# Moving the last sixteen tiles' layer-norm statistics from the end of the gated scan into the second MLP stage

A Trainium2 kernel in raw Bass, reviewed for correctness before it was run.

## The reference

~~~python
import numpy as np
import jax
import jax.numpy as jnp
def _softmax(x, axis=-1):
    return jax.nn.softmax(x, axis=axis)
def _gelu(x):
    return jax.nn.gelu(x, approximate=True)
def _silu(x):
    return jax.nn.silu(x)
def _sigmoid(x):
    return jax.nn.sigmoid(x)
def _layernorm(x, axis=-1, eps=1e-05):
    m = jnp.mean(x, axis=axis, keepdims=True)
    v = jnp.var(x, axis=axis, keepdims=True)
    return (x - m) / jnp.sqrt(v + eps)
def _scatter_add(tgt, idx, src, axis=0):
    return tgt.at[idx].add(src)
def _segment_sum(src, seg, n):
    return jax.ops.segment_sum(src, seg, n)
kernel_name = 'mk_conv_seq_d2_conv_nhwc384_r2_1a9451'
def setup_inputs(seed: int=0):
    np.random.seed(seed)
    _w = jnp.asarray
    def _rec_inputs():
        import jax
        import jax.numpy as jnp
        _gk = jax.random.key(seed)
        x = -0.0004039 + 1 * jax.random.normal(jax.random.fold_in(_gk, 1), (8, 32, 32, 192), jnp.float32)
        return x
    x = _rec_inputs()
    def _L0_conv_setup():
        import jax, jax.numpy as jnp
        import numpy as np
        DIM = 192
        H = 32
        W = 32
        NB = 8
        BS = DIM // NB
        WF = W // 2 + 1
        EPS = 1e-05
        def _layernorm(x, g, b):
            mu = jnp.mean(x, axis=-1, keepdims=True)
            var = jnp.mean(jnp.square(x - mu), axis=-1, keepdims=True)
            return (x - mu) * jax.lax.rsqrt(var + EPS) * g + b
        key = jax.random.key(seed)
        ks = jax.random.split(key, 8)
        scale = 0.02
        x = jax.random.normal(ks[0], (8, H, W, DIM), dtype=jnp.float32)
        w1 = scale * jax.random.normal(ks[1], (H, WF, NB, BS, BS, 2), dtype=jnp.float32)
        b1 = scale * jax.random.normal(ks[2], (H, WF, NB, BS, 2), dtype=jnp.float32)
        norm1_w = jnp.ones((DIM,), jnp.float32)
        norm1_b = jnp.zeros((DIM,), jnp.float32)
        norm2_w = jnp.ones((DIM,), jnp.float32)
        norm2_b = jnp.zeros((DIM,), jnp.float32)
        lim1 = 1.0 / np.sqrt(DIM)
        lim2 = 1.0 / np.sqrt(4 * DIM)
        mlp_w1 = jax.random.uniform(ks[3], (DIM, 4 * DIM), jnp.float32, -lim1, lim1)
        mlp_b1 = jax.random.uniform(ks[4], (4 * DIM,), jnp.float32, -lim1, lim1)
        mlp_w2 = jax.random.uniform(ks[5], (4 * DIM, DIM), jnp.float32, -lim2, lim2)
        mlp_b2 = jax.random.uniform(ks[6], (DIM,), jnp.float32, -lim2, lim2)
        return {'x': x, 'w1': w1, 'b1': b1, 'norm1_w': norm1_w, 'norm1_b': norm1_b, 'norm2_w': norm2_w, 'norm2_b': norm2_b, 'mlp_w1': mlp_w1, 'mlp_b1': mlp_b1, 'mlp_w2': mlp_w2, 'mlp_b2': mlp_b2}
    _L0_conv_all = _L0_conv_setup()
    _L0_conv_in = {k: v for k, v in _L0_conv_all.items() if k in ('w1', 'b1', 'norm1_w', 'norm1_b', 'norm2_w', 'norm2_b', 'mlp_w1', 'mlp_b1', 'mlp_w2', 'mlp_b2')}
    del _L0_conv_all
    def _L1_conv_setup():
        import jax, jax.numpy as jnp
        import numpy as np
        B, H, W, C, T = (16, 32, 32, 192, 8)
        HID = int(4.0 * C)
        EPS = 1e-06
        def _ln(x, scale, bias):
            mu = jnp.mean(x, axis=-1, keepdims=True)
            var = jnp.mean(jnp.square(x - mu), axis=-1, keepdims=True)
            return (x - mu) * jax.lax.rsqrt(var + EPS) * scale + bias
        key = jax.random.key(seed)
        ks = jax.random.split(key, 8)
        w = lambda k, shape: jax.random.normal(k, shape, jnp.float32) * 0.02
        return {'x': jax.random.normal(ks[0], (B, H, W, C), jnp.float32), 'norm1_scale': jnp.ones((C,), jnp.float32), 'norm1_bias': jnp.zeros((C,), jnp.float32), 'Wu': w(ks[1], (C, C)), 'bu': jnp.zeros((C,), jnp.float32), 'Wg': w(ks[2], (C, C)), 'bg': jnp.zeros((C,), jnp.float32), 'A': w(ks[3], (C, C)), 'norm2_scale': jnp.ones((C,), jnp.float32), 'norm2_bias': jnp.zeros((C,), jnp.float32), 'mlp_w1': w(ks[4], (C, HID)), 'mlp_b1': jnp.zeros((HID,), jnp.float32), 'mlp_w2': w(ks[5], (HID, C)), 'mlp_b2': jnp.zeros((C,), jnp.float32)}
    _L1_conv_all = _L1_conv_setup()
    _L1_conv_in = {k: v for k, v in _L1_conv_all.items() if k in ('norm1_scale', 'norm1_bias', 'Wu', 'bu', 'Wg', 'bg', 'A', 'norm2_scale', 'norm2_bias', 'mlp_w1', 'mlp_b1', 'mlp_w2', 'mlp_b2')}
    del _L1_conv_all
    return {'x': x, 'L0_conv_w1': _L0_conv_in['w1'], 'L0_conv_b1': _L0_conv_in['b1'], 'L0_conv_norm1_w': _L0_conv_in['norm1_w'], 'L0_conv_norm1_b': _L0_conv_in['norm1_b'], 'L0_conv_norm2_w': _L0_conv_in['norm2_w'], 'L0_conv_norm2_b': _L0_conv_in['norm2_b'], 'L0_conv_mlp_w1': _L0_conv_in['mlp_w1'], 'L0_conv_mlp_b1': _L0_conv_in['mlp_b1'], 'L0_conv_mlp_w2': _L0_conv_in['mlp_w2'], 'L0_conv_mlp_b2': _L0_conv_in['mlp_b2'], 'L1_conv_norm1_scale': _L1_conv_in['norm1_scale'], 'L1_conv_norm1_bias': _L1_conv_in['norm1_bias'], 'L1_conv_Wu': _L1_conv_in['Wu'], 'L1_conv_bu': _L1_conv_in['bu'], 'L1_conv_Wg': _L1_conv_in['Wg'], 'L1_conv_bg': _L1_conv_in['bg'], 'L1_conv_A': _L1_conv_in['A'], 'L1_conv_norm2_scale': _L1_conv_in['norm2_scale'], 'L1_conv_norm2_bias': _L1_conv_in['norm2_bias'], 'L1_conv_mlp_w1': _L1_conv_in['mlp_w1'], 'L1_conv_mlp_b1': _L1_conv_in['mlp_b1'], 'L1_conv_mlp_w2': _L1_conv_in['mlp_w2'], 'L1_conv_mlp_b2': _L1_conv_in['mlp_b2']}
def reference(x, L0_conv_w1, L0_conv_b1, L0_conv_norm1_w, L0_conv_norm1_b, L0_conv_norm2_w, L0_conv_norm2_b, L0_conv_mlp_w1, L0_conv_mlp_b1, L0_conv_mlp_w2, L0_conv_mlp_b2, L1_conv_norm1_scale, L1_conv_norm1_bias, L1_conv_Wu, L1_conv_bu, L1_conv_Wg, L1_conv_bg, L1_conv_A, L1_conv_norm2_scale, L1_conv_norm2_bias, L1_conv_mlp_w1, L1_conv_mlp_b1, L1_conv_mlp_w2, L1_conv_mlp_b2):
    import jax
    import jax.numpy as jnp
    def _L0_conv_ref(x, w1, b1, norm1_w, norm1_b, norm2_w, norm2_b, mlp_w1, mlp_b1, mlp_w2, mlp_b2):
        import jax, jax.numpy as jnp
        import numpy as np
        DIM = 192
        H = 32
        W = 32
        NB = 8
        BS = DIM // NB
        WF = W // 2 + 1
        EPS = 1e-05
        def _layernorm(x, g, b):
            mu = jnp.mean(x, axis=-1, keepdims=True)
            var = jnp.mean(jnp.square(x - mu), axis=-1, keepdims=True)
            return (x - mu) * jax.lax.rsqrt(var + EPS) * g + b
        B, h, w, C = x.shape
        residual = x
        xn = _layernorm(x, norm1_w, norm1_b)
        xf = jnp.fft.rfft2(xn.astype(jnp.float32), axes=(1, 2), norm='ortho')
        xf = xf.reshape(B, h, w // 2 + 1, NB, BS)
        w1c = jax.lax.complex(w1[..., 0], w1[..., 1])
        b1c = jax.lax.complex(b1[..., 0], b1[..., 1])
        o1 = jnp.einsum('bhwni,hwnio->bhwno', xf, w1c) + b1c
        o1 = jax.lax.complex(jax.nn.relu(o1.real), jax.nn.relu(o1.imag))
        o1 = o1.reshape(B, h, w // 2 + 1, C)
        xs = jnp.fft.irfft2(o1, s=(h, w), axes=(1, 2), norm='ortho')
        xm = _layernorm(xs, norm2_w, norm2_b)
        hdn = jax.nn.gelu(xm @ mlp_w1 + mlp_b1, approximate=False)
        mlp_out = hdn @ mlp_w2 + mlp_b2
        return xs + residual + mlp_out
    def _L1_conv_ref(x, norm1_scale, norm1_bias, Wu, bu, Wg, bg, A, norm2_scale, norm2_bias, mlp_w1, mlp_b1, mlp_w2, mlp_b2):
        import jax, jax.numpy as jnp
        import numpy as np
        B, H, W, C, T = (16, 32, 32, 192, 8)
        HID = int(4.0 * C)
        EPS = 1e-06
        def _ln(x, scale, bias):
            mu = jnp.mean(x, axis=-1, keepdims=True)
            var = jnp.mean(jnp.square(x - mu), axis=-1, keepdims=True)
            return (x - mu) * jax.lax.rsqrt(var + EPS) * scale + bias
        xn = _ln(x, norm1_scale, norm1_bias)
        u = jnp.einsum('bhwc,cd->bhwd', xn, Wu) + bu
        g = jax.nn.sigmoid(jnp.einsum('bhwc,cd->bhwd', xn, Wg) + bg)
        def step(h, _):
            h = g * jnp.einsum('bhwc,cd->bhwd', h, A) + (1.0 - g) * u
            return (h, None)
        h_last, _ = jax.lax.scan(step, jnp.zeros_like(u), None, length=T)
        x = x + h_last
        xn2 = _ln(x, norm2_scale, norm2_bias)
        m = jax.nn.gelu(jnp.einsum('bhwc,cf->bhwf', xn2, mlp_w1) + mlp_b1)
        m = jnp.einsum('bhwf,fc->bhwc', m, mlp_w2) + mlp_b2
        return x + m
    def _gn(v, G=32, eps=1e-05):
        B_, H_, W_, C_ = v.shape
        g = v.reshape(B_, H_, W_, G, C_ // G)
        m = jnp.mean(g, axis=(1, 2, 4), keepdims=True)
        s = jnp.var(g, axis=(1, 2, 4), keepdims=True)
        return ((g - m) / jnp.sqrt(s + eps)).reshape(v.shape)
    def _ln_c(v, eps=1e-06):
        m = jnp.mean(v, axis=-1, keepdims=True)
        s = jnp.var(v, axis=-1, keepdims=True)
        return (v - m) / jnp.sqrt(s + eps)
    def _ln_t(v, eps=1e-05):
        m = jnp.mean(v, axis=-1, keepdims=True)
        s = jnp.var(v, axis=-1, keepdims=True)
        return (v - m) / jnp.sqrt(s + eps)
    def _to_tokens(v):
        B_, H_, W_, C_ = v.shape
        return v.reshape(B_, H_ * W_, C_)
    def _from_tokens(t, like):
        return t.reshape(like.shape)
    x = _L0_conv_ref(x, L0_conv_w1, L0_conv_b1, L0_conv_norm1_w, L0_conv_norm1_b, L0_conv_norm2_w, L0_conv_norm2_b, L0_conv_mlp_w1, L0_conv_mlp_b1, L0_conv_mlp_w2, L0_conv_mlp_b2)
    x = _L1_conv_ref(x, L1_conv_norm1_scale, L1_conv_norm1_bias, L1_conv_Wu, L1_conv_bu, L1_conv_Wg, L1_conv_bg, L1_conv_A, L1_conv_norm2_scale, L1_conv_norm2_bias, L1_conv_mlp_w1, L1_conv_mlp_b1, L1_conv_mlp_w2, L1_conv_mlp_b2)
    return x
_drawn_inputs = setup_inputs
def setup_inputs(seed=0):
    import zlib
    import numpy as np
    out = dict(_drawn_inputs(seed))
    spreads = {'L0_conv_norm1_w': (1.0, 0.2),
     'L0_conv_norm1_b': (0.0, 0.417),
     'L0_conv_norm2_w': (1.0, 0.2),
     'L0_conv_norm2_b': (0.0, 0.378),
     'L1_conv_norm1_scale': (1.0, 0.595),
     'L1_conv_norm1_bias': (0.0, 0.55),
     'L1_conv_bu': (0.0, 0.1),
     'L1_conv_bg': (0.0, 0.8),
     'L1_conv_norm2_scale': (1.0, 0.6),
     'L1_conv_norm2_bias': (0.0, 0.8),
     'L1_conv_mlp_b1': (0.0, 0.295),
     'L1_conv_mlp_b2': (0.0, 0.1)}
    factors = {'L0_conv_mlp_b1': 3.903, 'L0_conv_mlp_b2': 2.671, 'L1_conv_Wg': 2.778, 'L1_conv_A': 2.748}
    for name, (base, spread) in spreads.items():
        noise = np.random.default_rng([zlib.crc32(name.encode()), seed]).standard_normal(out[name].shape)
        drawn = base * np.exp(spread * noise) if base else spread * noise
        out[name] = jnp.asarray(drawn.astype(out[name].dtype))
    for name, factor in factors.items():
        out[name] = (out[name] * factor).astype(out[name].dtype)
    return out
~~~

## The kernel before

This version passed the check below.

Parts that the change does not touch are left out, as marked.

~~~python
import itertools
from contextlib import ExitStack
import numpy as np
import concourse.bass as bass
from concourse import mybir
F32 = mybir.dt.float32
F32R = mybir.dt.float32r
ALU = mybir.AluOpType
ACT = mybir.ActivationFunctionType
P = 128
B, H, W, C = 8, 32, 32, 192
WF = W // 2 + 1
NB, BS = 8, 24
HID = 4 * C
TOK = B * H * W
NT = TOK // P
TPB = NT // B
HH = P // W
HALF = C // 2
NH = NB // 2
NG = WF // 2
GT = 4
NGRP = NT // GT
LATE = 5 * TPB
GTOK = GT * P
MT = HID // P
C1 = C - P
STEPS = 8
# ... lines 29 to 63 left out
def held(nc, dve, scratch, sem, value):
    passed(dve, sem, value)
    nc.vector.memset(next(scratch), 0.0)
def rolled(eng, count, body, head=1, tail=2):
    for i in range(head):
        body(i)
# ... lines 70 to 73 left out
class Shared:
    def __init__(self, nc, ctx, t):
        sb = lambda name, shape, dt=F32: ctx.enter_context(nc.sbuf_tensor(name, shape, dt))
# ... lines 77 to 82 left out
        self.sem = lambda name: ctx.enter_context(nc.semaphore(name))
# ... lines 84 to 106 left out
    def weights(self, ctx):
        sb = lambda name, shape, dt=F32: ctx.enter_context(self.nc.sbuf_tensor(name, shape, dt))
# ... lines 109 to 148 left out
SCAN_W = UG11.stop
def build(nc, t, out):
    with ExitStack() as ctx:
        sh = Shared(nc, ctx, t)
        F1 = nc.dram_tensor("rows_spectrum", [W, H, B, C], F32, kind="Internal").ap()
        F2 = nc.dram_tensor("rows_mixed", [B, H, W, C], F32, kind="Internal").ap()
        fourier(nc, t, sh, F1, F2)
        sh.weights(ctx)
        with nc.sbuf_tensor("XS", [P, NT, C], F32) as XS:
# ... lines 158 to 161 left out
def fourier(nc, t, sh, F1, F2):
    X = sh.X
    with ExitStack() as ctx:
        def sb(name, shape, dt=F32):
            return ctx.enter_context(nc.sbuf_tensor(name, shape, dt))
        def sem(name):
            return ctx.enter_context(nc.semaphore(name))
# ... lines 169 to 185 left out
        S = [sb(f"S{s}", [HALF + NH, 2 * NH * B, 2 * H]) for s in range(2)]
# ... lines 187 to 190 left out
        Y = sb("Y", [P, H, BS])
        Yt = sb("Yt", [P, BS, H])
        Z = sb("Z", [P, B, 2, HALF])
        d3 = sb("d3", [P, B * C])
        ps = ctx.enter_context(nc.psum_tensor("psF", [P, 8, 512], F32))
# ... lines 196 to 212 left out
        N_CONST = 3 + 4
        UNITS = 2 * (NG + 1)
# ... lines 215 to 303 left out
        def _(act):
# ... lines 305 to 307 left out
            for s in range(2):
                act.dma_start(gamma[:, s:s + 1], t["L0_conv_norm1_w"].rearrange("(s c o) -> s c o", s=2, o=1)[s]).then_inc(consts, 16)
                act.dma_start(beta[:, s:s + 1], t["L0_conv_norm1_b"].rearrange("(s c o) -> s c o", s=2, o=1)[s]).then_inc(consts, 16)
            def root(b, s):
                act.wait_ge(eps_in, b + 1)
                nc.scalar.activation(sd[s][:, :], mvb[s][:, :, 1], ACT.Sqrt).then_inc(rooted, 1)
# ... lines 314 to 358 left out
            def group(g):
                for s in range(2):
# ... lines 361 to 364 left out
                    else:
                        act.wait_ge(xh_done, 4 * (2 * (g + 1) + s + 1))
                        expand(act, s, xh[s])
            rolled(act, NG, group, 1, 1)
            for u in range(2 * NG, UNITS):
                unit(u, 1)
        @block.vector
        def _(dve):
            def measure(i, s):
                b = 2 * i + s
                dve.wait_ge(x_in[s], 16 * (i + 1))
                held(nc, dve, scratch, aggr, TPB * b)
                for k in range(TPB):
                    nc.vector.bn_stats(st[:, k, :], X[:, b * TPB + k, :]).then_inc(stats, 1)
                passed(dve, normed, TPB // 2 * (b - 1))
                held(nc, dve, scratch, normed_a, TPB // 2 * (b - 1))
# ... lines 381 to 383 left out
                dve.wait_ge(aggr, TPB * (b + 1))
                nc.vector.tensor_scalar(mvb[s][:, :, 1], mvb[s][:, :, 1], EPS0, None, ALU.add).then_inc(eps_in, 1)
            def scales(b, s):
                dve.wait_ge(rooted, b + 1)
# ... lines 388 to 396 left out
            def pair(i, last=False):
                scales(2 * i, 0)
                measure(i, 1)
                normalise(2 * i, 0)
                scales(2 * i + 1, 1)
                if not last:
                    measure(i + 1, 0)
                normalise(2 * i + 1, 1)
            measure(0, 0)
            pair(0)
            with dve.Fori(1, B // 2 - 1) as i:
                pair(i)
            pair(B // 2 - 1, True)
            dve.wait_ge(consts, 16 * N_CONST)
            nc.vector.tensor_scalar(dc[:, :], beta[:, :], float(np.sqrt(H * W)), None, ALU.mult).then_inc(dc_done, 1)
            def channels_out(u, s, g0=False):
                for q in range(2):
# ... lines 414 to 417 left out
                    for r in range(2):
                        nc.vector.tensor_scalar(
                            xh[s][:, r, 4 * q:4 * q + 4, :].rearrange("p b (k h) -> p b k h", k=2),
                            v[:, r], gamma[:, s:s + 1], None, ALU.mult).then_inc(xh_done if not g0 else k16_done, 1)
            for s in range(2):
                channels_out(s, s, True)
                dve.wait_ge(k16_done, 7 * s + 4)
                dve.wait_ge(dc_done, 1)
                nc.vector.tensor_scalar(xh[s][:, 0, :, 0], xh[s][:, 0, :, 0], dc[:, s:s + 1], None,
                                        ALU.add).then_inc(xh_done, 4)
                dve.wait_ge(k16_dft, s + 1)
                v = ps[0:HALF, 6 + s, :].rearrange("p (b r h) -> p r b h", b=B, r=2)
                for r in range(2):
                    nc.vector.tensor_scalar(x16[s][:, r], v[:, r], gamma[:, s:s + 1], None,
                                            ALU.mult).then_inc(k16_done, 1)
                if s == 0:
                    nc.vector.tensor_scalar(dc[:, 0:1], dc[:, 0:1], 1.0, None, ALU.mult).then_inc(k16_done, 1)
            def sums(u, s, bins=2):
                for j in range(4):
# ... lines 437 to 444 left out
            def rectify(u, s, g):
# ... lines 446 to 450 left out
                nc.vector.tensor_scalar(
                    Z[:, :, s, :].rearrange("p b (n o) -> p b n o", n=NH),
                    Yt[:, :, :].rearrange("p o (n b) -> p b n o", n=NH), 0.0, None, ALU.max).then_inc(relu, 1)
            def inverse_out(g):
                for j in range(4):
# ... lines 456 to 468 left out
            group(1)
            with dve.Fori(2, NG - 1) as g:
                group(g)
            group(NG - 1)
# ... lines 473 to 482 left out
        def _(pe):
# ... lines 484 to 493 left out
            for s in range(2):
                rows(0, s)
            with pe.Fori(1, B // 2) as i:
                for s in range(2):
                    rows(i, s)
# ... lines 499 to 548 left out
            for g in range(2):
                group(g, g, 1)
            with pe.Fori(1, NG // 2 - 1) as gg:
                for p in range(2):
                    group(2 * gg + p, p, gg + 1)
# ... lines 554 to 559 left out
def inverse_rows(nc, t, sh, XS, F2):
    mv = sh.mv
    with ExitStack() as ctx:
        def sb(name, shape, dt=F32):
            return ctx.enter_context(nc.sbuf_tensor(name, shape, dt))
        def sem(name):
            return ctx.enter_context(nc.semaphore(name))
        DEPTH = 4
# ... lines 568 to 573 left out
        ps = ctx.enter_context(nc.psum_tensor("psI", [P, 8, 512], F32))
# ... lines 575 to 605 left out
        def _(act):
            def pair(i):
                for s in range(2):
                    b = 2 * i + s
                    for q in range(4):
                        act.wait_ge(rows_done, 4 * b + q + 1)
                        nc.scalar.activation(XS[:, bass.ds(b * TPB + 2 * q, 2), :],
                                             ps[:, 4 * s + q, 0:2 * C].rearrange("p (t c) -> p t c", t=2),
                                             ACT.Copy).then_inc(xs_done, 1)
            for i in range(2):
                pair(i)
            high_parts(nc.scalar, act, splits, w_loaded, 16 * len(loads), w_hi)
            with act.Fori(2, B // 2) as i:
                pair(i)
            sh.load_table(0, ACT.Sqrt)
        @block.vector
        def _(dve):
            def image(b):
                passed(dve, aggr, TPB * b)
                for k in range(TPB):
                    if k % 2 == 0:
                        held(nc, dve, scratch, xs_done, 4 * b + k // 2 + 1)
                    nc.vector.bn_stats(st[:, k, :], XS[:, b * TPB + k, :]).then_inc(stats, 1)
                passed(dve, filed, b)
                held(nc, dve, scratch, stats, TPB * (b + 1))
                for k in range(TPB):
                    nc.vector.bn_aggr(mvb[:, k, :], st[:, k, :]).then_inc(aggr, 1)
                dve.wait_ge(aggr, TPB * (b + 1))
                nc.vector.tensor_scalar(mv[:, bass.ds(b * TPB, TPB), :], mvb[:, :, :], 1.0, None,
                                        ALU.mult).then_inc(filed, 1)
            image(0)
            with dve.Fori(1, LATE // TPB) as b:
                image(b)
        @block.gpsimd
# ... lines 640 to 643 left out
    for raw, hi, lo in splits:
        scalar.activation(hi, raw, ACT.Copy).then_inc(done, 1)
def low_parts(nc, pool, splits, hi_done, lo_done):
    for n, (raw, hi, lo) in enumerate(splits):
        pool.wait_ge(hi_done, n + 1)
        nc.gpsimd.tensor_tensor(lo, raw, hi.bitcast(F32), ALU.subtract).then_inc(lo_done, 1)
def mlp(nc, t, sh, pre, wname, bname, gelu, eps, XS, out):
    X, mv, ident = sh.X, sh.mv, sh.ident
    SRC = X if XS is None else XS
    w1h, w1l, w2hl = sh.w1h, sh.w1l, sh.w2hl
    b1, b2 = sh.b1[pre], sh.b2[pre]
    gam, bet = sh.columns[pre + wname], sh.columns[pre + bname]
    with ExitStack() as ctx:
        def sb(name, shape, dt=F32):
            return ctx.enter_context(nc.sbuf_tensor(pre + name, shape, dt))
        def sem(name):
            return ctx.enter_context(nc.semaphore(pre + name))
        sd, rs = sb("sd", [P, NT]), sb("rs", [P, NT])
        xn = sb("xn", [P, GT, 2 * P])
        y = sb("y", [P, 2, GTOK])
        thi, tlo = sb("thi", [P, GTOK], F32R), sb("tlo", [P, GTOK], F32R)
        tst = sb("tst", [P, GTOK], F32R)
        hf = sb("hf", [P, 3, GTOK])
        hhi, hlo = sb("hhi", [P, MT, GTOK], F32R), sb("hlo", [P, MT, GTOK], F32R)
        part = sb("part", [P, 2, C])
        st = sb("st", [P, GT, 6])
        mvb = sb("mvb", [P, GT, 2])
        LT = GT
        LG = (NT - LATE) // LT
        st_x, mv_x = sb("st_x", [P, LT, 6]), sb("mv_x", [P, LT, 2])
        stats_x, aggr_x, filed_x = sem("stats_x"), sem("aggr_x"), sem("filed_x")
        first_tiles = slice(0, NT if XS is None else LATE)
        scratch = words(sb("scratch", [P, 16]))
        filed = sem("filed")
        ps = ctx.enter_context(nc.psum_tensor(pre + "ps", [P, 8, 512], F32))
        TB, RB, AB = 0, 2, 4
        (loaded, w_hi, w_lo, eps_in, rooted, recip, normed, tposed, y_done, t_hi, t_lo, fc1, act1, h_hi, h_lo, fc2,
         parted, x_done, stats, aggr, biased) = (sem(n) for n in (
             "loaded", "w_hi", "w_lo", "eps_in", "rooted", "recip", "normed", "tposed", "y_done", "t_hi", "t_lo",
             "fc1", "act1", "h_hi", "h_lo", "fc2", "parted", "x_done", "stats", "aggr", "biased"))
        stored = sem("stored")
        N = NGRP
        loads, splits = (sh.scan_loads(), sh.scan_splits()) if out is None else ([], [])
        zeroed = sem("zeroed")
        block = ctx.enter_context(nc.Block())
        @block.sync
        def _(sp):
            if loads:
                sp.wait_ge(zeroed, 1)
                for dst, src in loads:
                    sp.dma_start(dst, src).then_inc(loaded, 16)
            if out is not None:
                o_v = out.rearrange("b (t hh) w c -> (hh w) (b t) c", hh=HH)
                def store(i):
                    sp.wait_ge(x_done, GT * (i + 1))
                    sp.dma_start(o_v[:, bass.ds(GT * i, GT), :], X[:, bass.ds(GT * i, GT), :]).then_inc(stored, 16)
                with sp.Fori(0, N - 1) as i:
                    store(i)
                for n in range(GT * (N - 1), NT):
                    sp.wait_ge(x_done, n + 1)
                    sp.dma_start(o_v[:, n:n + 1, :], X[:, n:n + 1, :]).then_inc(stored, 16)
                sp.wait_ge(stored, 16 * (N - 1 + GT))
        @block.gpsimd
        def _(pool):
            if loads:
                nc.gpsimd.memset(sh.raw[:, A01_UPPER.start:A11.stop], 0.0).then_inc(zeroed, 1)
            def group(i):
                if XS is None:
                    pool.wait_ge(normed, GT * (i + 1))
                if XS is None:
                    for k in range(GT):
                        nc.gpsimd.tensor_tensor(X[:, GT * i + k, :], X[:, GT * i + k, :], b2[:, :],
                                                ALU.add).then_inc(biased, 1)
                else:
                    tiles = bass.ds(GT * i, GT)
                    nc.gpsimd.tensor_tensor(X[:, tiles, :], X[:, tiles, :], XS[:, tiles, :], ALU.add).then_inc(biased, GT)
            with pool.Fori(0, N) as i:
                group(i)
            if loads:
                low_parts(nc, pool, splits, w_hi, w_lo)
        @block.scalar
        def _(act):
            def root(n, tiles):
                act.wait_ge(eps_in, n)
                nc.scalar.activation(sd[:, tiles], sd[:, tiles], ACT.Sqrt).then_inc(rooted, 1)
                sh.load_table(n, gelu)
            root(1, first_tiles)
            def channels(i):
                for k in range(2):
                    act.wait_ge(tposed, 2 * i + k + 1)
                    passed(act, t_lo, 2 * (i - 1) + k + 1)
                    nc.scalar.activation(y[:, k, :], ps[:, TB + k, :], ACT.Identity, bias=bet[:, k:k + 1],
                                         scale=gam[:, k:k + 1]).then_inc(y_done, 1)
                for k, dst in enumerate((thi, tst)):
                    act.wait_ge(y_done, 2 * i + k + 1)
                    passed(act, fc1, MT * i)
                    nc.scalar.activation(dst[:, :], y[:, k, :], ACT.Copy).then_inc(t_hi, 1)
            def hidden(i, m):
                n = MT * i + m
                act.wait_ge(fc1, n + 1)
                passed(act, h_lo, n - 2)
                nc.scalar.activation(hf[:, m % 3, :], ps[:, RB + m % 2, :], gelu,
                                     bias=b1[:, m:m + 1]).then_inc(act1, 1)
            def high(i, m):
                n = MT * i + m
                act.wait_ge(act1, n + 1)
                if m == 0:
                    passed(act, fc2, GT * i)
                nc.scalar.activation(hhi[:, m, :], hf[:, m % 3, :], ACT.Copy).then_inc(h_hi, 1)
            def group(i):
                channels(i)
                for m in range(MT):
                    hidden(i, m)
                    if m:
                        high(i, m - 1)
                high(i, MT - 1)
            if XS is None:
                rolled(act, N, group, 1, 0)
            else:
                rolled(act, LG + 2, group, 1, 0)
                root(2, slice(LATE, NT))
                with act.Fori(LG + 2, N) as i:
                    group(i)
            if loads:
                high_parts(nc.scalar, act, splits, loaded, 16 * len(loads), w_hi)
                sh.load_table(0, ACT.Sqrt)
        @block.vector
        def _(dve):
            def add_eps(tiles):
                nc.vector.tensor_scalar(sd[:, tiles], mv[:, tiles, 1], eps, None, ALU.add).then_inc(eps_in, 1)
            def invert(n, tiles):
                dve.wait_ge(rooted, n)
                nc.vector.reciprocal(rs[:, tiles], sd[:, tiles]).then_inc(recip, 1)
                dve.wait_ge(recip, n)
            add_eps(first_tiles)
            invert(1, first_tiles)
            def measure_source(n):
                at = LATE + LT * n
                for k in range(LT):
                    if k == 0:
                        held(nc, dve, scratch, aggr_x, LT * n)
                    nc.vector.bn_stats(st_x[:, k, :], XS[:, at + k, :]).then_inc(stats_x, 1)
                passed(dve, filed_x, n)
                held(nc, dve, scratch, stats_x, LT * (n + 1))
                for k in range(LT):
                    nc.vector.bn_aggr(mv_x[:, k, :], st_x[:, k, :]).then_inc(aggr_x, 1)
                dve.wait_ge(aggr_x, LT * (n + 1))
                nc.vector.tensor_scalar(mv[:, bass.ds(at, LT), :], mv_x[:, :, :], 1.0, None, ALU.mult).then_inc(filed_x, 1)
            def normalise(i):
                passed(dve, tposed, 2 * i)
                for k in range(GT):
                    n = GT * i + k
                    for to, fr in ((slice(0, C), slice(0, C)), (slice(C, 2 * P), slice(P, C))):
                        ins = nc.vector.tensor_scalar(xn[:, k, to], SRC[:, n, fr], mv[:, n, 0:1],
                                                      rs[:, bass.ds(n, 1)], ALU.subtract, ALU.mult)
                    ins.then_inc(normed, 1)
            normalise(0)
            def low_channels(i):
                dve.wait_ge(t_hi, 2 * i + 1)
                nc.vector.tensor_tensor(tlo[:, :], y[:, 0, :], thi[:, :].bitcast(F32), ALU.subtract).then_inc(t_lo, 1)
                dve.wait_ge(t_hi, 2 * i + 2)
                nc.vector.tensor_tensor(tst[C1:P, :], y[C1:P, 1, :], tst[C1:P, :].bitcast(F32),
                                        ALU.subtract).then_inc(t_lo, 1)
            def low_hidden(i, m):
                dve.wait_ge(h_hi, MT * i + m + 1)
                nc.vector.tensor_tensor(hlo[:, m, :], hf[:, m % 3, :], hhi[:, m, :].bitcast(F32),
                                        ALU.subtract).then_inc(h_lo, 1)
            def output(i, k):
                n = GT * i + k
# ... lines 813 to 817 left out
                nc.vector.tensor_tensor(X[:, n, :], ps[:, AB + k, C:2 * C], part[:, k % 2, :],
                                        ALU.add).then_inc(x_done, 1)
            def measure(i, k):
                if out is None:
                    n = GT * i + k
                    if k == 0:
                        passed(dve, aggr, GT * i)
                    held(nc, dve, scratch, x_done, n + 1)
                    nc.vector.bn_stats(st[:, k, :], X[:, n, :]).then_inc(stats, 1)
            def collect(i):
                if out is None:
                    passed(dve, filed, i)
                    held(nc, dve, scratch, stats, GT * (i + 1))
                    for k in range(GT):
                        nc.vector.bn_aggr(mvb[:, k, :], st[:, k, :]).then_inc(aggr, 1)
                    dve.wait_ge(aggr, GT * (i + 1))
                    nc.vector.tensor_scalar(mv[:, bass.ds(GT * i, GT), :], mvb[:, :, :], 1.0, None,
                                            ALU.mult).then_inc(filed, 1)
            def group(i):
                head = isinstance(i, int) and i == 0
                low_channels(i)
                if not (isinstance(i, int) and i == N - 1):
                    normalise(i + 1)
                for m in range(MT):
                    if not head and m < GT:
                        output(i - 1, m)
                    low_hidden(i, m)
                if not head:
                    for k in range(GT):
                        measure(i - 1, k)
                    collect(i - 1)
            if XS is None:
                rolled(dve, N, group, 2, 1)
            else:
                group(0)
                group(1)
                measure_source(0)
                with dve.Fori(2, LG + 1) as i:
                    group(i)
                    measure_source(i - 1)
                dve.wait_ge(filed_x, LG)
                add_eps(slice(LATE, NT))
                with dve.Fori(LG + 1, LG + 3) as i:
                    group(i)
                invert(2, slice(LATE, NT))
                with dve.Fori(LG + 3, N - 1) as i:
                    group(i)
                group(N - 1)
            for k in range(GT):
                output(N - 1, k)
                measure(N - 1, k)
            collect(N - 1)
        @block.tensor
        def _(pe):
            def turn(i):
                for k in range(2):
                    passed(pe, y_done, 2 * (i - 1) + k + 1)
                    for j in range(GT):
                        if k == 0:
                            pe.wait_ge(normed, GT * i + j + 1)
                            src = xn[:, j, 0:P]
                        else:
                            src = xn[:, j, P:2 * P]
                        mm = pe.transpose(ps[:, TB + k, P * j:P * j + P], src, ident[:, :])
                    mm.then_inc(tposed, 1)
            def first(i):
                for m in range(MT):
                    n = MT * i + m
                    cut = slice(P * m, P * m + P)
                    passed(pe, act1, n - 1)
                    terms = [(w1h[:, 0, cut], thi), (w1l[:, 0, cut], thi), (w1h[:, 1, cut], tst),
                             (w1l[:, 1, cut], tst), (w1h[:, 0, cut], tlo)]
                    if m == 0:
                        pe.wait_ge(t_hi, 2 * i + 1)
                    for q, (w, x) in enumerate(terms):
# ... lines 893 to 896 left out
            def second(i, by_tile=False):
# ... lines 898 to 902 left out
                for m, k in order:
                    if k == 0:
                        pe.wait_ge(h_lo, MT * i + m + 1)
                    cut = slice(P * k, P * k + P)
                    full = (hhi[:, m, cut], w2hl[:, m].rearrange("p a c -> p (a c)"), ps[:, AB + k, 0:2 * C])
                    low = (hlo[:, m, cut], w2hl[:, m, 0, :], ps[:, AB + k, C:2 * C])
# ... lines 909 to 915 left out
            def group(i):
                turn(i + 1)
                second(i)
                first(i + 1)
            rolled(pe, N - 1, group, 1, 0)
            second(N - 1, True)
def gated_scan(nc, t, sh):
# ... lines 923 to 925 left out
    with ExitStack() as ctx:
        def sb(name, shape, dt=F32):
            return ctx.enter_context(nc.sbuf_tensor("sc_" + name, shape, dt))
        def sem(name):
            return ctx.enter_context(nc.semaphore("sc_" + name))
        NP = NT // (4 * GT)
        ST = 2 * GT
        sd, rs, shift = sb("sd", [P, NT]), sb("rs", [P, NT]), sb("shift", [P, NT])
        xn = sb("xn", [P, GT, 3 * P])
        y = sb("y", [P, 2, GTOK])
# ... lines 936 to 938 left out
        ych, ycl = [yh, hi[1]], [yl, lo[1]]
        st = sb("st", [P, 2 * ST, 6])
        mvb = sb("mvb", [P, 2 * ST, 2])
        scratch = words(sb("scratch", [P, 16]))
        ps = ctx.enter_context(nc.psum_tensor("sc_ps", [P, 8, 512], F32))
# ... lines 944 to 948 left out
        Q = [{n: sem(f"{n}{c}") for n in names} for c in range(2)]
        loads, splits = sh.mlp_loads("L1_conv_"), sh.mlp_splits()
        MM = 3 * (2 + STEPS - 1)
        HL = 3 * (STEPS - 1)
        ROUNDS = [("back", 0, 0), ("back", 0, 1), ("back", 0, 2), ("turn", 1, 0), ("turn", 1, 1), ("back", 0, 3),
                  ("turn", 1, 2), ("back", 1, 0), ("back", 1, 1), ("back", 1, 2), ("back", 1, 3),
                  ("turn", 0, 0), ("turn", 0, 1), ("turn", 0, 2)]
        BRING = {(3, 0): 0, (3, 1): 1, (4, 0): 2}
        NORM0 = {(1, 0): 0, (1, 1): 1, (2, 0): 2, (2, 1): 3}
        NORM1 = {(4, 1): 0, (5, 0): 1, (5, 1): 2, (6, 0): 3}
        LAST_BANKS = [6, 7, 0, 1, 2, 3, 4, 5]
# ... lines 960 to 965 left out
        def column(j):
            return slice(0, 1) if j < 2 else slice(1, 2)
        @block.gpsimd
        def _(pool):
# ... lines 970 to 981 left out
            def pair(i):
                low_channels(2 * i + 1, 1)
                for s in range(1, STEPS - 1):
                    for c in range(2):
                        low(i, c, s)
                        if (s, c) in BRING and not (isinstance(i, int) and i == NP - 1):
                            low_channels(2 * i + 2, 0, [BRING[s, c]])
            low_channels(0, 0)
            rolled(pool, NP, pair, 0, 1)
            low_parts(nc, pool, splits, w_hi, w_lo)
        @block.scalar
        def _(act):
# ... lines 994 to 997 left out
            def normalise(m, quarters=range(GT)):
                for j in quarters:
                    for k in range(2):
                        n = m * ST + GT * k + j
                        for to, fr in ((slice(P * k, P * k + P), slice(0, P)),
                                       (slice(2 * P + C1 * k, 2 * P + C1 * k + C1), slice(P, C))):
                            ins = nc.scalar.activation(xn[:, j, to], X[:, n, fr], ACT.Identity,
                                                       bias=shift[:, bass.ds(n, 1)], scale=rs[:, bass.ds(n, 1)])
# ... lines 1006 to 1014 left out
            def branch(i, c, w):
                q = Q[c]
                lower, upper = slice(0, C1), slice(C1, P)
                u, g = (prod[c], bu, ACT.Identity), (gate[c], bg, ACT.Sigmoid)
                dst, bias, func = u if w == "U" else g
# ... lines 1020 to 1039 left out
            def pair(i):
# ... lines 1041 to 1047 left out
                for s in range(1, STEPS - 1):
                    for c in range(2):
                        high(i, c, s)
                        if isinstance(i, int) and i == NP - 1:
                            continue
                        if (s, c) in NORM0:
# ... lines 1054 to 1059 left out
            normalise(1)
            rolled(act, NP, pair, 0, 1)
            high_parts(nc.scalar, act, splits, loaded, 16 * len(loads), w_hi)
            sh.load_table(0, ACT.Sqrt)
        @block.vector
        def _(dve):
            nc.vector.tensor_scalar(sd[:, :], mv[:, :, 1], EPS1, None, ALU.add).then_inc(eps_in, 1)
            dve.wait_ge(rooted, 1)
            nc.vector.reciprocal(rs[:, :], sd[:, :]).then_inc(recip, 1)
# ... lines 1069 to 1093 left out
            def add_back(i, c, k, bank):
# ... lines 1095 to 1097 left out
                for a, b, part in ((0, P, v[:, 0:2 * P]), (P, C, v[:, 2 * P:])):
                    dst = X[:, bass.ds(m * ST, ST), a:b].rearrange("p (h j) c -> p h j c", h=2)[:, :, k]
                    nc.vector.tensor_tensor(dst, dst, part.rearrange("p (h c) -> p h c", h=2), ALU.add).then_inc(x_done, 1)
            def measure(i, n):
                if n % ST == 0:
                    passed(dve, aggr, 2 * ST * i)
                    held(nc, dve, scratch, x_done, 4 * GT * i + 2 * GT * (n // ST + 1))
                nc.vector.bn_stats(st[:, n, :], X[:, i * 2 * ST + n, :]).then_inc(stats, 1)
            def collect(i):
                passed(dve, filed, i)
                held(nc, dve, scratch, stats, 2 * ST * (i + 1))
                for k in range(2 * ST):
                    nc.vector.bn_aggr(mvb[:, k, :], st[:, k, :]).then_inc(aggr, 1)
                dve.wait_ge(aggr, 2 * ST * (i + 1))
                nc.vector.tensor_scalar(mv[:, bass.ds(i * 2 * ST, 2 * ST), :], mvb[:, :, :], 1.0, None,
                                        ALU.mult).then_inc(filed, 1)
            def pair(i):
                back = not (isinstance(i, int) and i == 0)
                last = isinstance(i, int) and i == NP - 1
                for c in range(2):
                    for k in range(GT):
                        if back:
                            add_back(i - 1, c, k, bank_of["back", c, k])
                        if (c, k) == (1, 0):
                            fix(i, 0)
                        if (c, k) == (1, 2):
                            fix(i, 1)
                            step(i, 0, 1)
                for s in range(1, STEPS):
                    for c in range(2):
                        if (s, c) != (1, 0):
                            step(i, c, s)
                        n = 2 * (2 * (s - 1) + c - 1)
                        if back and 0 <= n < 2 * ST:
                            measure(i - 1, n)
                            measure(i - 1, n + 1)
                        if back and n == 2 * ST:
                            collect(i - 1)
                        if last and (s, c) == (STEPS - 1, 0):
                            results(0)
            def results(c):
                for k in range(GT):
                    add_back(NP - 1, c, k, LAST_BANKS[GT * c + k])
                for n in range(ST):
                    measure(NP - 1, ST * c + n)
            for j in range(GT):
                for k in range(2):
                    n = GT * k + j
                    for to, fr in ((slice(P * k, P * k + P), slice(0, P)),
                                   (slice(2 * P + C1 * k, 2 * P + C1 * k + C1), slice(P, C))):
                        ins = nc.vector.tensor_scalar(xn[:, j, to], X[:, n, fr], mv[:, n, 0:1], rs[:, n:n + 1],
                                                      ALU.subtract, ALU.mult)
                ins.then_inc(normed_first, 1)
            rolled(dve, NP, pair, 2, 1)
            results(1)
            collect(NP - 1)
        @block.tensor
        def _(pe):
            def turn(m, c, j):
                for k in range(GT):
                    if j == 0:
                        if isinstance(m, int) and m == 0:
                            pe.wait_ge(normed_first, k + 1)
                        else:
                            pe.wait_ge(normed, GT * (m - 1) + k + 1)
                    mm = pe.transpose(ps[:, bank_of["turn", c, j], P * k:P * k + P], xn[:, k, P * j:P * j + P], ident[:, :])
                mm.then_inc(tposed, 1)
            def turn_back(i, c, k, bank):
                q = Q[c]
                for j in range(3):
                    if k == 0:
                        pe.wait_ge(q["h_done"], HL * i + 3 * (STEPS - 2) + j + 1)
                    mm = pe.transpose(ps[:, bank, P * j:P * j + P], hid[c][:, j, P * k:P * k + P], ident[:, :])
                mm.then_inc(turned_back, 1)
            def bank_free(i, kind, c, j):
                n = ROUNDS.index((kind, c, j)) - 2
                at = i
                if n < 0:
                    n, at = n + len(ROUNDS), i - 1
                k2, c2, j2 = ROUNDS[n]
                if k2 == "back":
                    passed(pe, x_done, 4 * GT * (at - 1) + 2 * (GT * c2 + j2) + 2)
                else:
                    passed(pe, y_done, 3 * (2 * (at + 1 - c2) + c2) + j2 + 1)
            def back_round(i, c, k):
                if not (isinstance(i, int) and i == 0):
                    bank_free(i, "back", c, k)
                    turn_back(i - 1, c, k, bank_of["back", c, k])
            def turn_round(i, c, j):
                bank_free(i, "turn", c, j)
                turn(2 * i + 1 if c else 2 * i + 2, c, j)
            def product(c, w, h, l, high_in, low_in, midway=None, third_free=None):
                def bank(b):
                    return ps[:, 3 * c + b, :]
                def term(out, ww, rows, cols, x, j, first=False, last=False):
                    return pe.matmul(out, ww[rows, cols], x[rows, j, :], start=first, stop=last, skip_group_check=True)
                every, lower, upper = slice(0, P), slice(0, C1), slice(C1, P)
                if w == "A":
                    from_last, from_first = (every, A11), [(A01_LOWER, 0), (A01_UPPER, 1)]
# ... lines 1197 to 1224 left out
                term(bank(2), wh, *from_last, l, 2, last=True).then_inc(Q[c]["mm"], 1)
            def project(i, c, w, midway=None):
                q = Q[c]
                m = 2 * i + c
# ... lines 1229 to 1240 left out
            def advance(i, c, s):
                q = Q[c]
                last = isinstance(i, int) and (i, c, s) == (NP - 1, 1, STEPS - 1)
                product(c, "A", hi[c], lo[c], lambda j: pe.wait_ge(q["h_hi"], HL * i + 3 * (s - 1) + j + 1),
                        lambda j: pe.wait_ge(q["h_lo"], HL * i + 3 * (s - 1) + j + 1),
                        (lambda: last_back(0)) if last else None)
            def last_back(c):
                for k in range(GT):
                    turn_back(NP - 1, c, k, LAST_BANKS[GT * c + k])
            def pair(i):
                back_round(i, 0, 0)
# ... lines 1252 to 1262 left out
                for s in range(1, STEPS):
                    for c in range(2):
                        advance(i, c, s)
                        if (s, c) == (1, 0):
                            back_round(i, 1, 3)
                        if (s, c) in BRING and not (isinstance(i, int) and i == NP - 1):
                            turn_round(i, 0, BRING[s, c])
            for j in range(3):
                if j == 2:
                    pe.wait_ge(y_done, 1)
                turn(0, 0, j)
            rolled(pe, NP, pair, 2, 1)
            last_back(1)
_OUT = (B, H, W, C)
def kernel(**inputs):
    import concourse.bacc as _bacc
    from concourse.bass_utils import run_bass_kernel_spmd as _run
    nc = _bacc.Bacc("TRN2", target_bir_lowering=False, num_devices=1)
    arrays = {k: np.ascontiguousarray(v) for k, v in inputs.items()}
    arrays |= dict(zip(("fwd_w", "inv_w", "fwd_h", "fwd_h0", "inv_h"), dft_tables()))
    arrays |= {"block_ones": block_ones(), "ident": np.eye(P, dtype=np.float32)}
    t = {k: nc.dram_tensor(f"in_{k}", a.shape, mybir.dt.from_np(a.dtype), kind="ExternalInput").ap()
         for k, a in arrays.items()}
    out = nc.dram_tensor("out_0", _OUT, F32, kind="ExternalOutput").ap()
# ... lines 1287 to 1290 left out
~~~

## The change

The gated scan used to finish by measuring mean and variance of its last pair of tile groups, which lengthened the tail of that stage while the other engines had little to do. The change drops that closing measurement. The second MLP now measures tiles 48 to 63 itself, between its first groups, using the late-statistics path that the first MLP already has. A local `late` sets the split for each call, so both MLP calls share one schedule for the Vector and Scalar engines.

~~~diff
--- before.py
+++ after.py
@@ -667,13 +667,14 @@
         hhi, hlo = sb("hhi", [P, MT, GTOK], F32R), sb("hlo", [P, MT, GTOK], F32R)
         part = sb("part", [P, 2, C])
         st = sb("st", [P, GT, 6])
         mvb = sb("mvb", [P, GT, 2])
+        late = NT - 4 * GT if XS is None else LATE
         LT = GT
-        LG = (NT - LATE) // LT
+        LG = (NT - late) // LT
         st_x, mv_x = sb("st_x", [P, LT, 6]), sb("mv_x", [P, LT, 2])
         stats_x, aggr_x, filed_x = sem("stats_x"), sem("aggr_x"), sem("filed_x")
-        first_tiles = slice(0, NT if XS is None else LATE)
+        first_tiles, late_tiles = slice(0, late), slice(late, NT)
         scratch = words(sb("scratch", [P, 16]))
         filed = sem("filed")
         ps = ctx.enter_context(nc.psum_tensor(pre + "ps", [P, 8, 512], F32))
         TB, RB, AB = 0, 2, 4
@@ -756,15 +757,12 @@
                     hidden(i, m)
                     if m:
                         high(i, m - 1)
                 high(i, MT - 1)
-            if XS is None:
-                rolled(act, N, group, 1, 0)
-            else:
-                rolled(act, LG + 2, group, 1, 0)
-                root(2, slice(LATE, NT))
-                with act.Fori(LG + 2, N) as i:
-                    group(i)
+            rolled(act, LG + 2, group, 1, 0)
+            root(2, late_tiles)
+            with act.Fori(LG + 2, N) as i:
+                group(i)
             if loads:
                 high_parts(nc.scalar, act, splits, loaded, 16 * len(loads), w_hi)
                 sh.load_table(0, ACT.Sqrt)
         @block.vector
@@ -777,13 +775,13 @@
                 dve.wait_ge(recip, n)
             add_eps(first_tiles)
             invert(1, first_tiles)
             def measure_source(n):
-                at = LATE + LT * n
+                at = late + LT * n
                 for k in range(LT):
                     if k == 0:
                         held(nc, dve, scratch, aggr_x, LT * n)
-                    nc.vector.bn_stats(st_x[:, k, :], XS[:, at + k, :]).then_inc(stats_x, 1)
+                    nc.vector.bn_stats(st_x[:, k, :], SRC[:, at + k, :]).then_inc(stats_x, 1)
                 passed(dve, filed_x, n)
                 held(nc, dve, scratch, stats_x, LT * (n + 1))
                 for k in range(LT):
                     nc.vector.bn_aggr(mv_x[:, k, :], st_x[:, k, :]).then_inc(aggr_x, 1)
@@ -845,25 +843,22 @@
                 if not head:
                     for k in range(GT):
                         measure(i - 1, k)
                     collect(i - 1)
-            if XS is None:
-                rolled(dve, N, group, 2, 1)
-            else:
-                group(0)
-                group(1)
-                measure_source(0)
-                with dve.Fori(2, LG + 1) as i:
-                    group(i)
-                    measure_source(i - 1)
-                dve.wait_ge(filed_x, LG)
-                add_eps(slice(LATE, NT))
-                with dve.Fori(LG + 1, LG + 3) as i:
-                    group(i)
-                invert(2, slice(LATE, NT))
-                with dve.Fori(LG + 3, N - 1) as i:
-                    group(i)
-                group(N - 1)
+            group(0)
+            group(1)
+            measure_source(0)
+            with dve.Fori(2, LG + 1) as i:
+                group(i)
+                measure_source(i - 1)
+            dve.wait_ge(filed_x, LG)
+            add_eps(late_tiles)
+            with dve.Fori(LG + 1, LG + 3) as i:
+                group(i)
+            invert(2, late_tiles)
+            with dve.Fori(LG + 3, N - 1) as i:
+                group(i)
+            group(N - 1)
             for k in range(GT):
                 output(N - 1, k)
                 measure(N - 1, k)
             collect(N - 1)
@@ -1137,10 +1132,8 @@
                             results(0)
             def results(c):
                 for k in range(GT):
                     add_back(NP - 1, c, k, LAST_BANKS[GT * c + k])
-                for n in range(ST):
-                    measure(NP - 1, ST * c + n)
             for j in range(GT):
                 for k in range(2):
                     n = GT * k + j
                     for to, fr in ((slice(P * k, P * k + P), slice(0, P)),
@@ -1149,9 +1142,8 @@
                                                       ALU.subtract, ALU.mult)
                 ins.then_inc(normed_first, 1)
             rolled(dve, NP, pair, 2, 1)
             results(1)
-            collect(NP - 1)
         @block.tensor
         def _(pe):
             def turn(m, c, j):
                 for k in range(GT):
~~~

## The check

The check is the build for the chip, then a run in the instruction-level simulator with its race detector on. The run must end, and the outputs must be finite and agree with the reference within bounds. The ways it can end:

A. it passes
B. a data race: two accesses to the same memory (SBUF, PSUM or DRAM) that nothing orders, a PSUM bank conflict among them
C. a semaphore race: a wait that different increments can meet, or an increment or clear that is not ordered with a wait and can change what the wait sees
D. deadlock or hang: instructions wait on each other for ever, whether the build finds the cycle, the simulator stops, or the run times out
E. NaN or inf turns up in an output or on the way
F. wrong values: finite, but they differ from the reference by more than the check allows
G. a read of memory that was never written or still holds another tile's data, or an access out of bounds
H. the build refuses the kernel: no space, an operand or instruction that the hardware rules do not allow, or a check of the builder such as low-precision accumulation
I. the chip stops the program with an error

## The review, before the run

**Constants.** NT=64, GT=LT=4, N=16, MT=6, ST=8, NP=4. The first MLP keeps `late`=40 and LG=6, so its code is unchanged. The second MLP gets `late`=48 and LG=4.

**Coverage of mv.** In the scan, `pair(i)` still runs `collect(i - 1)` for i=1..3, which files tiles 0–47. The removed calls covered tiles 48–63. The MLP runs `measure_source(0)`, then `measure_source(i - 1)` for i=2,3,4, so n=0..3 and tiles 48–63. There is no gap. `add_eps(first_tiles)` reads only 0–47, so the stale first-norm statistics left in `mv[:, 48:]` are never used.

**Late values ready before use.** `dve.wait_ge(filed_x, LG)` asks for 4, and four increments exist. `invert(2, late_tiles)` runs before group 7. The first late tile is read by `normalise(12)`, inside group 11. `invert` also waits on `recip`, so the unwritten `sd` and `rs` columns 48–63 are filled in time.

**X now being the source.** In this call GpSimd changes X in place by adding b2, and `output` later overwrites it. GpSimd touches group 12 only after `pool.wait_ge(normed, GT * (i + 1))`, that is normed ≥ 52, which follows `normalise(12)`. All late `bn_stats` finish before DVE group 5, and DVE waits for them through `held(..., stats_x, LT * (n + 1))`. The statistics therefore see X before the bias, as the old ones did. Early outputs and stores touch other tiles.

**Deadlock.** ACT runs groups 0–5, then `root(2)` waits for eps_in ≥ 2. DVE raises that after group 4, which needs nothing from ACT beyond group 4. DVE group 6 needs ACT `channels(6)`, which follows `root(2)`; eps_in is already 2 by then. DVE then waits for rooted ≥ 2 after group 6. ACT group 5 needs `h_lo` from DVE group 5, which comes after `add_eps`. PE's `turn(i)` needs only `normed` and the `y_done` of ACT's `channels(i - 1)`. No cycle is found, and the first MLP has the same relative order.

**Trip counts.** DVE runs 0, 1, 2–4, 5–6, 7–14, 15. ACT runs 0, 1–5, 6–15. Each makes sixteen groups once.

**Semaphores.** The second `eps_in` increment cannot precede `root(1)`, because `invert(1)` waits for it. `stats_x`, `aggr_x` and `filed_x` belong to DVE alone. Reuse of `st_x` is guarded by `aggr_x` and of `mv_x` by `filed_x`. In the scan, x_done increments are unchanged, so the `bank_free` waits still match.

**Least trusted place: the stage boundary.** The removed `held(..., x_done, ...)` calls were what waited for the scan's last `add_back` writes. Those writes to X, and their reads of PSUM banks 2–5, can now be the last DVE work of the block with nothing waiting on them. Ordering rests on the end of `nc.Block()`.

The passing version already rests on it. ACT's last XS copies have no shown xs_done wait covering images 5–7, yet DVE reads those tiles in the next stage. The last `mv` write in the first MLP's `collect(N - 1)` only increments `filed`, and the scan's first DVE instruction reads it. The boundary therefore orders unfinished work, across engines and on one engine.

**PSUM in the scan tail.** `last_back` is ordered by `h_done`, not by the removed measurements. The x_done waits for pair 2's write-backs remain in `measure(2, 0)` and `measure(2, 8)`.

**Build and numerics.** `st_x`, `mv_x` and their semaphores were already allocated in both calls, so space is the same. `X[:, at + k, :]` with a loop index has the same form as other X reads. The body of `load_table` is not shown, but arguments 1 then 2 already occur in the first MLP. The statistics use the same instructions on the same values.

Chances: A 91%, B 3%, C 1%, D 2%, E 0.5%, F 1%, G 0.5%, H 0.7%, I 0.3%.

Forecast: A

## The result

The version passed the check.

## Which parts matter

Each of these was run through the same check:

- the change without its part at lines 849 to 865 (from `if XS is None:`) of the kernel before: deadlocked ("DeadlockException: Deadlock detected! / simulate(): machine quiescent with 13 timeline(s) still parked — deadlock: /   core 0 I-10513: parked on DeviceAcquire { device: Engine { engine: PE, component: WAIT_STAGE }, role: OTHER, parts: DeviceParts { mask: 65535, mode: 0 } }")

## Why

**The two engines must change together.** The one run with a part left out shows one direction of this; the converse, new DVE code with the old ACT schedule, was not run. It keeps the new ACT and measuring code, but returns DVE in the second MLP to `rolled(dve, N, group, 2, 1)`.

- ACT, in code order, runs groups 0 to 5 through `rolled(act, LG + 2, group, 1, 0)` with `LG` = 4. It then runs `root(2, late_tiles)`, whose first line is `act.wait_ge(eps_in, n)` with n = 2.
- DVE, in code order, issues `add_eps(first_tiles)` once, before group 0. That gives `eps_in` = 1. The second increment, `add_eps(late_tiles)`, stood in the removed part.

ACT therefore waits for an increment that is nowhere in the program. Six calls of `channels` have raised `t_hi` to 12. DVE's group 6 opens with `dve.wait_ge(t_hi, 2 * i + 1)`, which asks for 13, and PE's `first(6)` asks for the same value. Both wait on ACT's group 6, which lies behind `root(2)`.

The tool reported "machine quiescent with 13 timeline(s) still parked". The line it prints names PE and no semaphore, so this chain comes from the code and the counts. That variant would also have left `rs` columns 48 to 63 unwritten, but the run stopped first.

**Why the full change runs.** DVE does groups 0 to 4 before `add_eps(late_tiles)`, and these need nothing from ACT past its group 4. The second `eps_in` increment therefore arrives without needing the work behind `root(2)`. DVE's `invert(2, late_tiles)` waits for `rooted` = 2 only after its group 6, and ACT does `root(2)` before its own group 6.

**The split matches what was dropped.** The scan's `collect(i - 1)` still runs for i = 1 to 3 and files tiles 0 to 47. `late = NT - 4 * GT` is 48. `measure_source` runs with n = 0 to 3 and covers tiles 48 to 63, and `dve.wait_ge(filed_x, LG)` waits for all four. A `late` of 56 would leave tiles 48 to 55 normalised with older statistics still in `mv`, giving finite wrong values (not run).

**X is source and accumulator at once.** GpSimd adds `b2` into X in place. Its group 12 waits on `pool.wait_ge(normed, GT * (i + 1))`, which is 52, and only `normalise(12)`, in DVE group 11, brings `normed` there. The last late `bn_stats` follows DVE group 4 and is waited for by `held(nc, dve, scratch, stats_x, LT * (n + 1))`. The statistics see X without the bias, as the removed ones did. Measuring after GpSimd had reached those tiles would be a race or give wrong values (not run).

**Late columns before use.** `normalise(12)` is the first reader of `rs` column 48, and `invert` waits on `recip` well before it. Moving `invert` past group 11 would make `normalise(12)` read `rs` columns that this stage had not yet written (not run).

**What is not settled.** The removed `held(..., x_done, ...)` calls waited on the scan's last `add_back` writes. The pass shows that no race was reported without them, but what the end of `nc.Block()` does is not printed. The parts other than the DVE schedule were not left out one at a time, and no timing is shown.

## On a chip

The Trainium skill's page "VectorE: DVE Perf Modes" says that the pipeline drain does not make a same-engine read-after-write safe; the new path puts waits on `stats_x`, `aggr_x`, `filed_x` and `recip` between its dependent Vector steps, as the code shows. Whether the block end orders the scan's last `add_back` writes on a chip, and whether the move saves time there, rests on nothing shown.

## The review in hindsight

The forecast was right. The deciding step was "ACT runs groups 0–5, then `root(2)` waits for eps_in ≥ 2. DVE raises that after group 4, which needs nothing from ACT beyond group 4." The left-out run bears it out: with the DVE half gone, that wait has no second increment and the machine stops.

The coverage count (tiles 0–47 still filed by the scan, 48–63 measured in the MLP) and the `normed` ≥ 52 argument answered the question of stale statistics and that of a race with GpSimd on X, and the pass agrees with both.

The review placed least trust in the stage boundary and argued from earlier code that already depended on it. That was reasonable, and no race was reported. The run with a part removed put the sharper dependency elsewhere, in the pairing of `root(2, late_tiles)` with `add_eps(late_tiles)`. The review did trace that pairing, and no real flaw stands out.

## What to carry to other kernels

When a schedule shared by two calls gains a second handshake, count increments and waits on both engines for each call. One engine converted without the other can leave a wait that nothing meets, as here, and the tool may name a third engine further downstream. Place the producer and the waiter by trip number, and check that the producer needs nothing that comes after the waiter.
